# A change to a kernel

A Trainium2 kernel in raw Bass. Each change is traced through the code before it is run; then its result is given, and at the end why.

## The inputs

From the reference program:

~~~python
kernel_name = 'mk_conv_seq_d4_conv_nchw256_r2_39f99b'
~~~

The reference program's inputs, by name, type and shape:

~~~text
x: float32 [32, 128, 32, 32]
L0_conv_weight: float32 [4, 4, 32]
L0_conv_bias: float32 [4, 32]
L1_conv_ln_w: float32 [128]
L1_conv_ln_b: float32 [128]
L1_conv_W_in: float32 [512, 128]
L1_conv_conv_w: float32 [256, 4]
L1_conv_conv_b: float32 [256]
L1_conv_W_x: float32 [40, 256]
L1_conv_W_dt: float32 [256, 8]
L1_conv_b_dt: float32 [256]
L1_conv_A_log: float32 [256, 16]
L1_conv_Dp: float32 [256]
L1_conv_W_out: float32 [128, 256]
L2_conv_Wq: float32 [128, 128]
L2_conv_bq: float32 [128]
L2_conv_Wk: float32 [128, 128]
L2_conv_bk: float32 [128]
L2_conv_Wv: float32 [128, 128]
L2_conv_bv: float32 [128]
L2_conv_gamma: float32 [1]
L3_conv_theta_w: float32 [64, 128]
L3_conv_phi_w: float32 [64, 128]
L3_conv_conv_w: float32 [128, 128]
L3_conv_gamma: float32 [128]
L3_conv_beta: float32 [128]
~~~

## The kernel

This version passes the check below. Parts that the changes do not touch are left out, as marked.

~~~python
from contextlib import ExitStack
import concourse.bass as bass
from concourse import mybir
NB, C, HH, WW = 32, 128, 32, 32
L = HH * WW
F = C // 4
DI = 2 * C
NH = DI // C
NS = 16
KC = 4
DR = C // 16
# ... lines 12 to 21 stand in the diff
GL = GT * 128
EPS0, EPS_LN, EPS_BN = 1e-5, 1e-5, 1e-5
def build(nc, x, w0, b0, ln_w, ln_b, w_in, conv_w, conv_b, w_x, w_dt, b_dt, a_log, dp, w_out,
# ... lines 25 to 29 left out
    ctx = ExitStack()
# ... lines 31 to 52 stand in the diff
        w_k_t = sb("w_k_t", [128, C])
        w_v_t = sb("w_v_t", [128, C])
# ... lines 55 to 58 left out
        dp_diag = sb("dp_diag", [128, NH, 128])
        cvec = sb("cvec", [128, 32])
        neg_a = sb("neg_a", [128, NH, NS])
# ... lines 62 to 65 left out
        c_wb = cvec[:, 26:30]
        sums = sb("sums", [128, NB])
        gram = sb("gram", [128, 128])
# ... lines 69 to 80 left out
        xc = sb("xc", [128, NH, L])
# ... lines 82 to 100 stand in the diff
        ka = sb("ka", [128, L])
# ... lines 102 to 110 left out
        bst = sb("bst", [128, NB, NG // 2, 6])
# ... lines 112 to 125 stand in the diff
            return flat(t).rearrange("p (j n) -> p j n", j=TB)
        S = {}
        def s(name):
            if name not in S:
                S[name] = sem(name)
            return S[name]
# ... lines 132 to 139 stand in the diff
            s(f"fl{k}")
            s(f"out{k}")
# ... lines 142 to 152 stand in the diff
            scaled=NG // 2, out_ok=NG, bn_ok=NG // 2,
# ... lines 154 to 156 left out
        def wait(eng, name, b, k):
            value = b * PER[name] + k
            if isinstance(value, int) and value <= 0:
                return
            eng.wait_ge(S[name], value)
        def at(eng, name, value):
            if isinstance(value, int) and value <= 0:
# ... lines 164 to 172 stand in the diff
            (c_gam, gam.to_broadcast([128, 1])), (c_bng, bn_g), (c_bnb, bn_b), (c_cb, conv_b), (c_bdt, b_dt), (c_dp, dp),
# ... lines 174 to 177 left out
        TILE_AT = [6, 7, 11, 12, 13, 14, 15, 16]
        TILE_STEP = {16 * m + TILE_AT[t]: (m, t) for m in range(2) for t in range(TILES)}
        LATE = 4
        AT_C, AT_X, AT_Z, AT_P = 2, 5, 9, 11
        AT_R, AT_Q, AT_V = 3, 4, 6
        def cols(c):
            return slice(c * CH, (c + 1) * CH)
        mark = {}
        with nc.Block() as block:
            @block.gpsimd
            def _(pool):
                n = [0]
                def link(ins):
                    n[0] += 1
                    ins.then_inc(S["consts_made"], 1)
                    pool.wait_ge(S["consts_made"], n[0])
# ... lines 194 to 196 left out
                link(pool.memset(mask32[:, :], 0.0))
# ... lines 198 to 204 stand in the diff
                mark["consts"] = n[0]
                def front(fb, fc, r):
                    h = {AT_P + 3: 0, AT_P + 4: 1}.get(r)
                    if h is not None:
# ... lines 209 to 211 left out
                        pool.tensor_tensor(delta[:, h, cols(fc)], delta[:, h, cols(fc)], sp_l[:, h, :], ALU.add
                                           ).then_inc(S["delta_ok"], 1)
                        wait(pool, "delta_ok", fb, i)
                        wait(pool, "xc_ok", fb, i)
                        wait(pool, "x1_mm", fb - 1, fc + 1)
# ... lines 217 to 240 stand in the diff
                            if c == 0 and scan:
# ... lines 242 to 254 left out
            def _(dve):
# ... lines 256 to 258 left out
                dve.tensor_scalar(c_nshift, c_mean, -1.0 / L, None, ALU.mult).then_inc(S["mean0"], 1)
                n = [0]
                def link(ins, name="stats_chain"):
                    n[0] += 1
# ... lines 263 to 269 stand in the diff
                for h in range(NH):
# ... lines 271 to 273 left out
                def stat(m):
                    for q in range(2):
                        at(dve, "st_turned", 2 * m + q + 1)
                        at(dve, "st_gram", 2 * m + q - 1)
                        dve.tensor_copy(turned[q], psT[:, q, :]).then_inc(S["st_copied"], 1)
                stat(0)
                with dve.Fori(1, NB) as m:
# ... lines 281 to 287 stand in the diff
                link(dve.reduce_sum(dcov[:, 4:5], sums[:, :], AX))
# ... lines 289 to 291 left out
                dve.wait_ge(S["pe_setup"], 2)
# ... lines 293 to 337 left out
                dve.wait_ge(S["pe_setup"], 3)
                link(dve.tensor_copy(wcol[:, :], psT[:, 1, 0:4]))
                for i in range(4):
# ... lines 341 to 349 stand in the diff
                link(dve.tensor_copy(c_cc, psT[:, 1, 0:1]))
                mark["m0_done"] = n[0]
                def front(fb, fc, r):
                    for h, t in {AT_X + 1: [(0, 1), (0, 2)], AT_X + 3: [(0, 3), (1, 1)],
                                 AT_X + 4: [(1, 2), (1, 3)]}.get(r, []):
                        wait(dve, "tap0", fb, NH * fc + h + 1)
                        wait(dve, "conv", fb, (KC - 1) * (NH * fc + h) + t - 1)
# ... lines 357 to 406 stand in the diff
                        m, t = TILE_STEP[o - 1]
                        i = TILES * m + t
                        sl = i % 2
                        rs = i % (2 * GT)
                        wait(dve, "p_ok", a, i + 1)
                        wait(dve, "av_mm", a, i // GT - 1)
                        dve.reciprocal(rinv[:, rs:rs + 1], rsum[:, sl:sl + 1]).then_inc(S["rinv_ok"], 1)
# ... lines 414 to 448 left out
                def image(b, scan, more, att, late):
                    for c in range(NCH):
                        for r in range(NS):
                            k = NS * c + r
# ... lines 453 to 461 stand in the diff
                                rows(*front_of)
# ... lines 463 to 475 stand in the diff
                                front(*front_of, r)
# ... lines 477 to 504 left out
                        dve.tensor_tensor(fbuf[k], fbuf[k], xbuf[k], ALU.add).then_inc(S["fsum"], 1)
# ... lines 506 to 509 left out
            def _(act):
# ... lines 511 to 530 left out
                def front(fb, fc, r):
# ... lines 532 to 536 left out
                    if r == AT_C + 2:
# ... lines 538 to 540 left out
                        act.activation(rstd[:, :], lnv[:, :], ACT.Exp, scale=-0.5).then_inc(S["rs_ok"], 1)
                    if r == AT_X:
                        for h in range(NH):
                            wait(act, "xi_mm", fb, 2 * fc + h + 1)
                            lo = KC - 1 + fc * CH
                            act.activation(xi[:, h, lo:lo + CH], psT[:, h, :], ACT.Identity, bias=c_wb[:, h:h + 1]
# ... lines 547 to 553 stand in the diff
                    if r == AT_Z:
                        for h in range(NH):
                            wait(act, "conv", fb, (KC - 1) * (NH * fc + h + 1))
                            act.activation(xc[:, h, cols(fc)], xc[:, h, cols(fc)], ACT.Silu).then_inc(S["xc_ok"], 1)
                        for h in range(NH):
                            wait(act, "z_mm", fb, 2 * fc + h + 1)
                            act.activation(sz[:, h, cols(fc)], psT[:, h, :], ACT.Silu, bias=c_wb[:, NH + h:NH + h + 1]
# ... lines 561 to 568 stand in the diff
                        act.activation(sp_e[:, h, :], psT[:, h, :], ACT.Abs, bias=c_bdt[:, h:h + 1]
# ... lines 570 to 572 left out
                    if r in (AT_P + 2, AT_P + 3):
                        h = r - AT_P - 2
                        wait(act, "sp_abs", fb, 2 * fc + h + 1)
# ... lines 576 to 596 stand in the diff
                        i = TILES * m + t
                        for q in range(2):
                            wait(act, "turn", a, 2 * i + q + 1)
                            if t % GT == 0:
                                wait(act, "av_mm", a, i // GT - 1)
# ... lines 602 to 627 left out
                def spread(a, o):
                    if o - 3 in TILE_STEP and TILE_STEP[o - 3][1] % GT == GT - 1:
                        m, t = TILE_STEP[o - 3]
                        i = NG // 2 * m + t // GT
# ... lines 632 to 638 stand in the diff
                            k = NS * c + r
                            now = [(b - 1, k)] if att else []
                            if late and k < LATE:
                                now.append((b - 2, 2 * NS + k))
# ... lines 643 to 650 stand in the diff
                                if r == 1:
# ... lines 652 to 657 stand in the diff
                                spread(a, o)
                            if att and k == AT_R:
                                residual(b - 1, 1)
                            if scan and k == NS + AT_R:
# ... lines 662 to 669 stand in the diff
                            for a, o in now:
                                numer(a, o)
                            if front_of and r == AT_P:
                                front(*front_of, r)
# ... lines 674 to 680 stand in the diff
                with act.Fori(2, NB - 1) as b:
# ... lines 682 to 704 left out
            def _(pe):
                def mm(dst, lhsT, rhs, start=True, stop=True):
                    return pe.matmul(dst, lhsT, rhs, start=start, stop=stop)
                def wide(dst, lhsT, rhs, rows=128):
                    for c in range(NCH):
                        last = mm(dst[0:rows, c, :], lhsT, rhs[:, c * CH:(c + 1) * CH])
                    return last
# ... lines 712 to 718 stand in the diff
                    at(pe, "st_copied", 2 * (m - 1) + q + 1)
                    for j in range(4):
                        last = pe.transpose(psT[:, q, 128 * j:128 * j + 128],
                                            centred[k][:, (4 * q + j) * 128:(4 * q + j + 1) * 128], ident[:, :])
                    last.then_inc(S["st_turned"], 1)
                def st_gram(m, q, start=False, stop=False):
# ... lines 725 to 731 stand in the diff
                        st_turn(m + 1, 1 - k, q)
# ... lines 733 to 744 left out
                last.then_inc(S["pe_setup"], 1)
                pe.wait_ge(S["stats_chain"], mark["mixed"])
                for k in range(4):
# ... lines 748 to 755 stand in the diff
                pe.wait_ge(S["stats_chain"], mark["m0_done"])
                def front(what, fb, fc, att):
# ... lines 758 to 763 left out
                    if what == "gates":
# ... lines 765 to 768 left out
                        for h in range(NH):
                            mm(psT[:, h, :], w_in_t[:, DI + C * h:DI + C * h + C], xn[:, :]).then_inc(S["z_mm"], 1)
                    if what == "steps":
# ... lines 772 to 778 stand in the diff
                        if att:
                            wait(pe, "p_ok", *att["tile7"])
                        mm(psE[:, 0, :], avg[:, :], sq[:, :]).then_inc(S["var_mm"], 1)
                    if what == "inner":
# ... lines 783 to 785 left out
                        for h in range(NH):
                            mm(psT[:, h, :], w_in_t[:, C * h:C * h + C], xn[:, :]).then_inc(S["xi_mm"], 1)
                    if what == "rows":
                        wait(pe, "xc_ok", fb, 2 * fc + 2)
# ... lines 790 to 823 stand in the diff
                    mm(psE[:, 1, :], m0[:, :], xres[:, cols(ch)], stop=False)
                    for h in range(NH):
                        last = mm(psE[:, 1, :], w_out_t[:, h, :], g[:, h, cols(ch)], start=False, stop=(h == NH - 1))
                    last.then_inc(S["x1_mm"], 1)
                def energy(a, m, t, front, scan):
                    i = TILES * m + t
                    queries = (qa, x2)[m]
                    if t == 0:
# ... lines 832 to 835 left out
# ... lines 836 to 842 stand in the diff
                        last = mm(psE[:, c, :], queries[:, 128 * t:128 * t + 128], ka[:, cols(c)])
                    last.then_inc(S["e_mm"], 1)
# ... lines 845 to 871 left out
                def project(a, m, c, front, other):
# ... lines 873 to 883 left out
                    if m == 0:
# ... lines 885 to 889 left out
                        if c == NCH - 1:
                            last.then_inc(S["q_mm"], 1)
                def project_values(a, m, front):
# ... lines 893 to 896 left out
                    for j in range(TB):
# ... lines 898 to 919 stand in the diff
                    for c in range(NCH):
# ... lines 921 to 931 left out
                        for r in range(NS):
# ... lines 933 to 937 left out
                            def work(names):
                                for what in names.split():
                                    if what in FRONT:
                                        if front_of:
# ... lines 942 to 950 stand in the diff
                                    elif what == "residual":
                                        if att and c == 0:
                                            residual(b - 1, 1, front_of, (b - 2, 16) if late else None)
                                        if scan and c == 1:
                                            residual(b, 0, front_of, (b - 1, 8) if att else None)
                                    elif what in ("project0", "project1"):
                                        if att:
                                            project(b - 1, c, int(what == "project1"), front_of, late if c == 0 else scan)
                                    elif what == "project_values":
                                        if att:
                                            project_values(b - 1, c, front_of)
                                    for a, o in now:
                                        if what == "energy" and o in TILE_STEP:
                                            energy(a, *TILE_STEP[o], front_of, scan)
# ... lines 965 to 984 stand in the diff
# ... lines 985 to 989 left out
            def _(sp):
# ... lines 991 to 1002 left out
                def load_x(b):
                    sp.dma_start(xin[:, :], x[bass.ds(b, 1), :, :].rearrange("a c l -> c (a l)")).then_inc(S["x_in"], 16)
# ... lines 1005 to 1011 stand in the diff
                                     ).then_inc(S["f_out"], 16)
                    if att and scan:
                        wait(sp, "x1_mm", b - 1, 2)
                        load_residual(b, 1)
# ... lines 1016 to 1021 stand in the diff
                            load_residual(b + 1, 0)
                    if att:
# ... lines 1024 to 1029 stand in the diff
                    for k in range(SLOTS):
                        at(sp, f"out{k}", 16 * i)
                        sp.dma_start(fbuf[k], images(f_dram, i, k)).then_inc(S[f"fl{k}"], 16)
                        sp.dma_start(xbuf[k], images(x2_dram, i, k)).then_inc(S[f"fl{k}"], 16)
# ... lines 1034 to 1039 stand in the diff
                    image(b, True, True, True, True)
                image(NB - 1, True, False, True, True)
                wait(sp, "x1_mm", NB, 0)
# ... lines 1043 to 1068 left out
        w_in=np.asarray(L1_conv_W_in).T, conv_w=halves(L1_conv_conv_w), conv_b=halves(L1_conv_conv_b)[:, :, 0],
        w_x=halves(np.asarray(L1_conv_W_x).T), w_dt=np.asarray(L1_conv_W_dt).T, b_dt=halves(L1_conv_b_dt)[:, :, 0],
        a_log=halves(L1_conv_A_log), dp=halves(L1_conv_Dp)[:, :, 0], w_out=halves(np.asarray(L1_conv_W_out).T),
        w_q=np.asarray(L2_conv_Wq).T, b_q=col(L2_conv_bq), w_k=np.asarray(L2_conv_Wk).T, b_k=col(L2_conv_bk),
# ... lines 1073 to 1083 left out
~~~

## The check

Each version is built for the chip and then run in the instruction-level simulator with its race detector on. The run must end, and the outputs must be finite and agree with the reference within bounds. A version can fail by a data race, a semaphore race, a deadlock, NaN or inf, wrong values, a read of memory that it has not written, or a refusal by the build. The simulator fills memory that was never written with NaN and refuses most reads of bytes that still belong to an earlier tile. The race detector takes semaphore waits and drains, with what follows from them, as order. Queue order serves between TensorE's matmuls and transposes, except in the row-tile case below; on another engine it does not order a compute instruction's write after an earlier compute instruction's read, whatever the distance. It also counts as data races, when nothing orders them, two engines on one PSUM bank and 32-partition quadrant, reads included; two matmuls from different row tiles of one tiling mode into one bank and quadrant; and two Pool instructions in which different Q7 cores both read or both write the same 16 partitions, the cores being counted from each operand's start partition. A wait on an engine's compute instruction covers its earlier compute instructions. Most reads of SBUF or PSUM bytes last written under another tensor's name are refused, padding included.

## Change 1, to the kernel above

~~~diff
--- before.py
+++ after.py
@@ -12,10 +12,12 @@
 CH = 512
 NCH = L // CH
 BCR = 2 * NS
-NROW = 3 * BCR
+PAIRS = NS // 2
 TB = L // 128
 HD = C // 2
-STEPS = NCH * NS
+STEPS = NCH * NH * PAIRS
+RING = 4
+ADDS = 4
 TILES = TB
 GT = 2
 NG = 2 * TILES // GT
@@ -31,22 +33,22 @@
     with ctx:
         def sb(name, shape, dt=fp32):
             return ctx.enter_context(nc.sbuf_tensor(name, shape, dt))
-        def pb(name, shape):
+        def ps(name, shape):
             return ctx.enter_context(nc.psum_tensor(name, shape, fp32))
         def sem(name):
             return ctx.enter_context(nc.semaphore(name))
         x2_dram = nc.dram_tensor("x2_scratch", [NB, C, L], fp32).ap()
+        bc_dram = nc.dram_tensor("bc_scratch", [NCH, PAIRS, 4 * CH], fp32).ap()
         f_dram = nc.dram_tensor("f_scratch", [NB, C, L], fp32).ap()
         ident = sb("ident", [128, 128])
         mask32 = sb("mask32", [128, 32])
-        sel = sb("sel", [128, BCR, 128], bf16)
         cent = sb("cent", [128, 128])
         avg = sb("avg", [128, 128])
         m0 = sb("m0", [128, 128])
         m0_rows = sb("m0_rows", [128, 128])
         m0c = sb("m0c", [128, 128])
         w_in_t = sb("w_in_t", [128, 2 * DI])
-        w_x_t = sb("w_x_t", [128, NH, NROW + DR])
+        w_x_t = sb("w_x_t", [128, NH, BCR + DR])
         w_dt_t = sb("w_dt_t", [128, DI])
         w_out_t = sb("w_out_t", [128, NH, C])
         w_q_t = sb("w_q_t", [128, C])
@@ -82,19 +84,16 @@
         sz = sb("sz", [128, NH, L])
         sp_e = sb("sp_e", [128, NH, CH])
         sp_l = sb("sp_l", [128, NH, CH])
-        rem = sb("rem", [128, 2, CH])
         dts = sb("dts", [128, CH])
         delta = sb("delta", [128, NH, L])
         du = sb("du", [128, NH, L])
-        bc = sb("bc", [128, L], bf16)
-        mid = sb("mid", [128, CH], bf16)
-        da = sb("da", [128, 2, NH, CH])
-        dbu = sb("dbu", [128, 2, NH, CH])
-        hs = sb("hs", [128, 2, NH, CH])
-        hlast = sb("hlast", [128, NS, NH])
-        cs = sb("cs", [128, 2, CH])
-        pa = sb("pa", [128, 2, NH, CH])
-        pc = sb("pc", [128, NH, CH])
+        rows_out = sb("rows_out", [BCR, CH])
+        rows_all = sb("rows_all", [128, RING, 4, CH])
+        da = sb("da", [128, 2, 2, CH])
+        hs = sb("hs", [128, 2, 2, CH])
+        hlast = sb("hlast", [128, NH, NS])
+        pa = sb("pa", [128, 2, 2, CH])
+        pb = sb("pb", [128, ADDS, CH])
         x1 = sb("x1", [128, L])
         x1g = sb("x1g", [128, L])
         qa = sb("qa", [128, L])
@@ -112,14 +111,16 @@
         mv = sb("mv", [128, 2])
         g = du
         fbuf = [t[:, :, :] for t in (delta, xc)] + [t[:, :, :, :].rearrange("p a h n -> p a (h n)") for t in (hs, da)]
-        xbuf = [t[:, :, :] for t in (du, sz)] + [t[:, :, :, :].rearrange("p a h n -> p a (h n)") for t in (pa, dbu)]
+        xbuf = [t[:, :, :] for t in (du, sz)] + [pa[:, :, :, :].rearrange("p a h n -> p a (h n)"),
+                                                 rows_all[:, 0, :, :].rearrange("p (a h) n -> p a (h n)", a=2)]
         SLOTS = len(fbuf)
         ROUNDS = NB // (2 * SLOTS)
-        psE = pb("psE", [128, 2, CH])
-        psY = pb("psY", [128, NH, CH])
-        psR = pb("psR", [128, CH])
-        psT = pb("psT", [128, 2, CH])
-        psA = pb("psA", [128, CH])
+        psE = ps("psE", [128, 2, CH])
+        psY = ps("psY", [128, CH])
+        psU = ps("psU", [128, CH])
+        psD = ps("psD", [128, CH])
+        psT = ps("psT", [128, 2, CH])
+        psA = ps("psA", [128, CH])
         def flat(t):
             return t[:, :, :].rearrange("p a n -> p (a n)")
         def split(t):
@@ -132,8 +133,10 @@
         for name in ("weights_in", "consts_made", "setup_chain", "mean0", "stats_chain", "stats_act",
                      "st_centred", "st_turned", "st_copied", "st_gram",
                      "x_in", "xr_in0", "xr_in1", "x2_out", "f_out", "fin_chain", "fin_act", "pe_setup",
-                     "fscaled", "fsum"):
+                     "fscaled", "fsum", "rows_stored"):
             s(name)
+        for k in range(RING):
+            s(f"rl{k}")
         for k in range(4):
             s(f"xl{k}")
         for k in range(SLOTS):
@@ -142,11 +145,11 @@
         PER = dict(
             cent_mm=NCH, xcen_ok=NCH, sq_ok=NCH, var_mm=NCH, lnv_ok=NCH, rs_ok=NCH, xn_ok=NCH,
             xi_mm=2 * NCH, xi_ok=2 * NCH, tap0=2 * NCH, conv=2 * (KC - 1) * NCH, z_mm=2 * NCH, z_ok=2 * NCH, xc_ok=2 * NCH,
-            dbl_mm=NCH, dt_ok=NCH, hi_ok=NCH, r1_ok=NCH, midb_ok=NCH, mid_ok=NCH, r2_ok=NCH, low_ok=NCH,
+            dbl_mm=NCH, dt_ok=NCH, rows_ok=NCH,
             dpre_mm=2 * NCH, sp_abs=2 * NCH, sp_relu=2 * NCH, sp_exp=2 * NCH, sp_ln=2 * NCH,
             delta_ok=2 * NCH, du_ok=2 * NCH,
-            b_mm=STEPS, c_mm=STEPS, dbu_ok=STEPS, c_ok=STEPS, da_ok=2 * STEPS, h_ok=2 * STEPS,
-            hlast_ok=NS, prod=STEPS, pair=STEPS // 2, pair_mm=STEPS // 2, g_ok=NCH,
+            u_ok=2 * NCH, dbu_ok=2 * STEPS, da_ok=2 * STEPS, h_ok=2 * STEPS,
+            hlast_ok=STEPS // 2, prod=STEPS, pair=STEPS, pair_mm=STEPS, g_ok=2 * NCH,
             x1_mm=NCH, x1_ok=NCH, x1g_ok=NCH,
             rb_ok=NG, q_mm=1, k_mm=2, v_mm=2, q_ok=1, k_ok=2, v_ok=2,
             e_mm=16, nm_ok=16, p_ok=16, turn=32, pt_ok=32, rinv_ok=16, av_mm=NG,
@@ -164,9 +167,11 @@
                 return
             eng.wait_ge(S[name], value)
         PARAMS = [
-            (w_in_t[:, :], w_in), (w_x_t[:, :, 0:BCR], w_x[:, :, DR:]), (w_x_t[:, :, BCR:2 * BCR], w_x[:, :, DR:]),
-            (w_x_t[:, :, 2 * BCR:NROW], w_x[:, :, DR:]), (w_x_t[:, :, NROW:], w_x[:, :, 0:DR]),
-            (w_dt_t[NROW:NROW + DR, :], w_dt), (w_out_t[:, :, :], w_out), (w_q_t[:, :], w_q), (w_k_t[:, :], w_k),
+            (w_in_t[:, :], w_in), (w_x_t[:, :, BCR:], w_x[:, :, 0:DR]),
+            *((w_x_t[:, h, 0:BCR].rearrange("p (q s j) -> p s q j", s=2, j=2)[:, s_, :, :],
+               w_x[:, h, DR + NS * s_:DR + NS * s_ + NS].rearrange("p (q j) -> p q j", j=2))
+              for h in range(NH) for s_ in range(2)),
+            (w_dt_t[BCR:BCR + DR, :], w_dt), (w_out_t[:, :, :], w_out), (w_q_t[:, :], w_q), (w_k_t[:, :], w_k),
             (w_v_t[:, :], w_v), (th_r[:, :], th_w), (ph_r[:, :], ph_w), (cv_t[:, :], cv_w),
             (neg_a[:, :, :], a_log), (taps[:, :, :], conv_w), (w0s[:, :, :], w0),
             (c_b0, b0), (c_lnw, ln_w), (c_lnb, ln_b), (c_bq, b_q), (c_bk, b_k), (c_bv, b_v),
@@ -198,7 +203,6 @@
                 for q in range(4):
                     link(pool.affine_select(out=mask32[:, :], in_=mask32[:, :], compare_op=ALU.not_equal, fill=1.0,
                                             base=-32 * q, pattern=[[-1, 32]], channel_multiplier=1))
-                link(pool.tensor_copy(sel[:, :, :], mask32[:, :].unsqueeze(2).to_broadcast([128, BCR, 128])))
                 link(pool.memset(avg[:, :], 1.0 / C))
                 link(pool.tensor_tensor(cent[:, :], ident[:, :], avg[:, :], ALU.subtract))
                 link(pool.memset(xi[:, :, 0:KC - 1], 0.0))
@@ -217,24 +221,19 @@
                         pool.tensor_tensor(du[:, h, cols(fc)], delta[:, h, cols(fc)], xc[:, h, cols(fc)], ALU.mult
                                            ).then_inc(S["du_ok"], 1)
                 def products(b, k):
-                    pair, sl = k // 2, k % 2
+                    sl, slot = k % 2, k % RING
+                    h, q = divmod(k % NS, PAIRS)
                     wait(pool, "h_ok", b, 2 * k + 2)
-                    wait(pool, "c_ok", b, k + 1)
-                    c_all = cs[:, sl, :].unsqueeze(1).to_broadcast([128, NH, CH])
-                    if k % 2 == 0:
-                        wait(pool, "pair_mm", b, pair - 1)
-                        pool.tensor_tensor(pa[:, pair % 2, :, :], hs[:, sl, :, :], c_all, ALU.mult
-                                           ).then_inc(S["prod"], 1)
-                    else:
-                        wait(pool, "pair", b, pair)
-                        pool.tensor_tensor(pc[:, :, :], hs[:, sl, :, :], c_all, ALU.mult
-                                           ).then_inc(S["prod"], 1)
+                    wait(pool, "pair", b, k - 1)
+                    at(pool, f"rl{slot}", (b * (STEPS // RING) + k // RING + 1) * 16)
+                    pool.tensor_tensor(pa[:, sl, :, :], hs[:, sl, :, :], rows_all[:, slot, 2:4, :], ALU.mult
+                                       ).then_inc(S["prod"], 1)
                     if k < NS:
-                        pool.tensor_copy(hlast[:, k, :], hs[:, sl, :, CH - 1]).then_inc(S["hlast_ok"], 1)
-                    if k % 2 == 1:
-                        wait(pool, "prod", b, k + 1)
-                        pool.tensor_tensor(pa[:, pair % 2, :, :], pa[:, pair % 2, :, :], pc[:, :, :], ALU.add
-                                           ).then_inc(S["pair"], 1)
+                        pool.tensor_copy(hlast[:, h, 2 * q:2 * q + 2], hs[:, sl, :, CH - 1]).then_inc(S["hlast_ok"], 1)
+                    wait(pool, "prod", b, k + 1)
+                    wait(pool, "pair_mm", b, k - ADDS + 1)
+                    pool.tensor_tensor(pb[:, k % ADDS, :], pa[:, sl, 0, :], pa[:, sl, 1, :], ALU.add
+                                       ).then_inc(S["pair"], 1)
                 def image(b, scan, more):
                     for c in range(NCH):
                         for r in range(NS):
@@ -263,7 +262,7 @@
                     ins.then_inc(S[name], 1)
                     dve.wait_ge(S[name], n[0])
                 dve.wait_ge(S["pe_setup"], 1)
-                link(dve.tensor_copy(c_wb, psY[:, 0, 0:4]))
+                link(dve.tensor_copy(c_wb, psY[:, 0:4]))
                 link(dve.tensor_scalar(tp_t[:, :], psA[:, 0:C], float(C) ** -0.5, None, ALU.mult))
                 link(dve.tensor_scalar(w_in_t[:, :], w_in_t[:, :], c_lnw, None, ALU.mult))
                 link(dve.tensor_scalar(neg_a[:, :, :], neg_a[:, :, :], -1.0, None, ALU.mult))
@@ -281,7 +280,7 @@
                     stat(m)
                 dve.wait_ge(S["st_gram"], 2 * NB)
                 dve.wait_ge(S["st_centred"], NB)
-                link(dve.tensor_copy(gram[:, :], psR[:, 0:128]))
+                link(dve.tensor_copy(gram[:, :], psD[:, 0:128]))
                 for j in range(4):
                     link(dve.tensor_tensor(gram[:, 32 * j:32 * j + 32], gram[:, 32 * j:32 * j + 32], mask32[:, :], ALU.mult))
                     link(dve.reduce_sum(dcov[:, j:j + 1], gram[:, 32 * j:32 * j + 32], AX))
@@ -341,9 +340,9 @@
                     link(dve.tensor_scalar(m0[:, 32 * i:32 * i + 32], mask32[:, :], wcol[:, i:i + 1], None, ALU.mult))
                 mark["m0"] = n[0]
                 dve.wait_ge(S["pe_setup"], 4)
-                link(dve.tensor_tensor(c_c0, c_b0, psY[:, 0, 0:1], ALU.subtract))
+                link(dve.tensor_tensor(c_c0, c_b0, psY[:, 0:1], ALU.subtract))
                 link(dve.tensor_tensor(c_c0g, c_c0, c_gbv, ALU.add))
-                link(dve.tensor_copy(m0_rows[:, :], psY[:, 1, 0:128]))
+                link(dve.tensor_copy(m0_rows[:, :], psU[:, 0:128]))
                 mark["m0_rows"] = n[0]
                 dve.wait_ge(S["pe_setup"], 5)
                 link(dve.tensor_copy(m0c[:, :], psT[:, 0, 0:128]))
@@ -357,50 +356,37 @@
                         dve.scalar_tensor_tensor(out=xc[:, h, cols(fc)], in0=xi[:, h, fc * CH + t:fc * CH + t + CH],
                                                  scalar=taps[:, h, t:t + 1], in1=xc[:, h, cols(fc)],
                                                  op0=ALU.mult, op1=ALU.add).then_inc(S["conv"], 1)
-                    if r == AT_Z + 2:
-                        wait(dve, "r1_ok", fb, fc + 1)
-                        dve.tensor_copy(mid[2 * BCR:NROW, :], rem[2 * BCR:NROW, 0, :]).then_inc(S["mid_ok"], 1)
-                    if r == AT_Z + 3:
-                        wait(dve, "mid_ok", fb, fc + 1)
-                        dve.tensor_tensor(rem[2 * BCR:NROW, 1, :], rem[2 * BCR:NROW, 0, :], mid[2 * BCR:NROW, :],
-                                          ALU.subtract).then_inc(S["r2_ok"], 1)
-                    if r == AT_Z + 4:
-                        wait(dve, "r2_ok", fb, fc + 1)
-                        dve.tensor_copy(bc[2 * BCR:NROW, cols(fc)], rem[2 * BCR:NROW, 1, :]).then_inc(S["low_ok"], 1)
                 def normed(fb, fc):
                     wait(dve, "rs_ok", fb, fc + 1)
                     wait(dve, "xcen_ok", fb, fc + 1)
                     dve.tensor_tensor(xn[:, :], xcen[:, :], rstd[:, :], ALU.mult).then_inc(S["xn_ok"], 1)
                 def rows(fb, fc):
                     wait(dve, "dbl_mm", fb, fc + 1)
-                    dve.tensor_copy(dts[NROW:NROW + DR, :], psE[NROW:NROW + DR, 0, :]).then_inc(S["dt_ok"], 1)
-                    wait(dve, "hi_ok", fb, fc + 1)
-                    dve.tensor_tensor(rem[0:NROW, 0, :], psE[0:NROW, 0, :], bc[0:NROW, cols(fc)], ALU.subtract
-                                      ).then_inc(S["r1_ok"], 1)
-                def inputs(b, k):
-                    ch, sl = k // NS, k % 2
-                    wait(dve, "b_mm", b, k + 1)
-                    if k % NS == 0:
-                        wait(dve, "du_ok", b, NH * (ch + 1))
-                    wait(dve, "h_ok", b, 2 * (k - 1))
-                    dve.tensor_tensor(dbu[:, sl, :, :], psR[:, :].unsqueeze(1).to_broadcast([128, NH, CH]),
-                                      du[:, :, cols(ch)], ALU.mult).then_inc(S["dbu_ok"], 1)
-                def scans(b, k):
-                    ch, n_ = divmod(k, NS)
-                    sl = k % 2
-                    wait(dve, "prod", b, k - 1)
-                    wait(dve, "hlast_ok", b, min(k - 1, NS))
-                    if ch:
-                        wait(dve, "hlast_ok", b, n_ + 1)
-                    wait(dve, "dbu_ok", b, k + 1)
-                    for h in range(NH):
-                        wait(dve, "da_ok", b, 2 * k + h + 1)
-                        dve.tensor_tensor_scan(hs[:, sl, h, :], da[:, sl, h, :], dbu[:, sl, h, :],
-                                               hlast[:, n_, h:h + 1] if ch else 0.0, ALU.mult, ALU.add
-                                               ).then_inc(S["h_ok"], 1)
-                def gate(b, ch):
-                    wait(dve, "pair_mm", b, NS // 2 * (ch + 1))
-                    dve.tensor_tensor(g[:, :, cols(ch)], psY[:, :, :], sz[:, :, cols(ch)], ALU.mult
+                    dve.tensor_copy(dts[BCR:BCR + DR, :], psE[BCR:BCR + DR, 0, :]).then_inc(S["dt_ok"], 1)
+                def scans(b, k, j):
+                    ch, r = divmod(k, NS)
+                    h, q = divmod(r, PAIRS)
+                    sl, slot = k % 2, k % RING
+                    if q == 0 and j == 0:
+                        wait(dve, "du_ok", b, NH * ch + h + 1)
+                        wait(dve, "dbu_ok", b, 2 * k)
+                        dve.tensor_copy(psU[:, :], du[:, h, cols(ch)]).then_inc(S["u_ok"], 1)
+                        wait(dve, "u_ok", b, NH * ch + h + 1)
+                    if j == 0:
+                        at(dve, f"rl{slot}", (b * (STEPS // RING) + k // RING + 1) * 16)
+                        wait(dve, "prod", b, k - 1)
+                        wait(dve, "hlast_ok", b, min(k - 1, NS))
+                    wait(dve, "h_ok", b, 2 * k + j)
+                    dve.tensor_tensor(psD[:, :], rows_all[:, slot, j, :], psU[:, :], ALU.mult).then_inc(S["dbu_ok"], 1)
+                    wait(dve, "dbu_ok", b, 2 * k + j + 1)
+                    wait(dve, "da_ok", b, 2 * k + j + 1)
+                    n_ = 2 * q + j
+                    dve.tensor_tensor_scan(hs[:, sl, j, :], da[:, sl, j, :], psD[:, :],
+                                           hlast[:, h, n_:n_ + 1] if ch else 0.0, ALU.mult, ALU.add
+                                           ).then_inc(S["h_ok"], 1)
+                def gate(b, ch, h):
+                    wait(dve, "pair_mm", b, NS * ch + PAIRS * (h + 1))
+                    dve.tensor_tensor(g[:, h, cols(ch)], psY[:, :], sz[:, h, cols(ch)], ALU.mult
                                       ).then_inc(S["g_ok"], 1)
                 def normalise(a, o):
                     if o - 1 in TILE_STEP:
@@ -453,9 +439,9 @@
                             now = [(b - 1, k)] if att else []
                             if late and k < LATE:
                                 now.append((b - 2, 2 * NS + k))
+                            front_of = (b, 1) if c == 0 and scan else (b + 1, 0) if c == 1 and more else None
                             if scan:
-                                inputs(b, k)
-                            front_of = (b, 1) if c == 0 and scan else (b + 1, 0) if c == 1 and more else None
+                                scans(b, k, 0)
                             if front_of and r == AT_C + 3:
                                 normed(*front_of)
                             if front_of and r == AT_Z + 2:
@@ -463,13 +449,15 @@
                             for a, o in now:
                                 normalise(a, o)
                             if att and k == 2:
-                                gate(b - 1, 1)
+                                gate(b - 1, 1, 1)
                             if scan and k == NS + 2:
-                                gate(b, 0)
+                                gate(b, 0, 1)
+                            if scan and r == PAIRS + 2:
+                                gate(b, c, 0)
                             if front_of and r == AT_Z:
                                 front(*front_of, r)
                             if scan:
-                                scans(b, k)
+                                scans(b, k, 1)
                             if att and k == AT_Q + 1:
                                 query(b - 1)
                             if front_of and r != AT_Z:
@@ -547,7 +535,7 @@
                                            ).then_inc(S["xi_ok"], 1)
                     if r in (AT_X, AT_X + 1):
                         h = r - AT_X
-                        wait(act, "pair_mm", fb - 1, NS // 2 * (fc + 1))
+                        wait(act, "pair_mm", fb - 1, NS * (fc + 1))
                         wait(act, "xi_ok", fb, 2 * fc + h + 1)
                         act.activation(xc[:, h, cols(fc)], xi[:, h, fc * CH:fc * CH + CH], ACT.Identity,
                                        bias=c_cb[:, h:h + 1], scale=taps[:, h, 0:1]).then_inc(S["tap0"], 1)
@@ -561,8 +549,8 @@
                                            ).then_inc(S["z_ok"], 1)
                     if r == AT_Z + 1:
                         wait(act, "dbl_mm", fb, fc + 1)
-                        act.activation(bc[0:NROW, cols(fc)], psE[0:NROW, 0, :], ACT.Copy).then_inc(S["hi_ok"], 1)
-                        act.preload_act_table_set("natural_log_exp_and_others")
+                        at(act, "rows_stored", (fb * NCH + fc) * 16)
+                        act.activation(rows_out[:, :], psE[0:BCR, 0, :], ACT.Copy).then_inc(S["rows_ok"], 1)
                     if r in (AT_P, AT_P + 1):
                         h = r - AT_P
                         wait(act, "dpre_mm", fb, 2 * fc + h + 1)
@@ -576,21 +564,15 @@
                         act.activation(sp_e[:, h, :], sp_e[:, h, :], ACT.Exp, scale=-1.0).then_inc(S["sp_exp"], 1)
                         wait(act, "sp_exp", fb, 2 * fc + h + 1)
                         act.activation(sp_l[:, h, :], sp_e[:, h, :], ACT.Ln, bias=1.0).then_inc(S["sp_ln"], 1)
-                def middle(fb, fc):
-                    wait(act, "r1_ok", fb, fc + 1)
-                    act.activation(bc[BCR:2 * BCR, cols(fc)], rem[BCR:2 * BCR, 0, :], ACT.Copy).then_inc(S["midb_ok"], 1)
                 def decay(b, k):
-                    ch, n = divmod(k, NS)
-                    for h in range(NH):
-                        if n == 0:
-                            wait(act, "delta_ok", b, NH * ch + h + 1)
-                        wait(act, "h_ok", b, 2 * (k - 2) + h + 1)
-                        act.activation(da[:, k % 2, h, :], delta[:, h, cols(ch)], ACT.Exp,
-                                       scale=neg_a[:, h, n:n + 1]).then_inc(S["da_ok"], 1)
-                def c_row(b, k):
-                    wait(act, "c_mm", b, k + 1)
-                    wait(act, "prod", b, k - 1)
-                    act.activation(cs[:, k % 2, :], psR[:, :], ACT.Copy).then_inc(S["c_ok"], 1)
+                    ch, r = divmod(k, NS)
+                    h, q = divmod(r, PAIRS)
+                    if q == 0:
+                        wait(act, "delta_ok", b, NH * ch + h + 1)
+                    for j in range(2):
+                        wait(act, "h_ok", b, 2 * (k - 2) + j + 1)
+                        act.activation(da[:, k % 2, j, :], delta[:, h, cols(ch)], ACT.Exp,
+                                       scale=neg_a[:, h, 2 * q + j:2 * q + j + 1]).then_inc(S["da_ok"], 1)
                 def turned_out(a, o):
                     if o - 1 in TILE_STEP:
                         m, t = TILE_STEP[o - 1]
@@ -632,7 +614,7 @@
                         wait(act, "av_mm", a, i + 1)
                         wait(act, "out_ok", a, i)
                         act.activation(rb[:, :], psA[:, GL:2 * GL], ACT.Copy).then_inc(S["rb_ok"], 1)
-                BEFORE_DECAY = (AT_C + 2, AT_Z + 1, AT_P + 1)
+                BEFORE_DECAY = (AT_C + 2, AT_P + 1)
                 def image(b, scan, more, att, late):
                     for c in range(NCH):
                         for r in range(NS):
@@ -643,8 +625,6 @@
                             front_of = (b, 1) if c == 0 and scan else (b + 1, 0) if c == 1 and more else None
                             if att and r == AT_Q + 1:
                                 key(b - 1, c)
-                            if scan:
-                                c_row(b, k)
                             if att and r == AT_V + 1:
                                 value(b - 1, c)
                             for a, o in now:
@@ -652,6 +632,8 @@
                                     turned_out(a, o)
                             if front_of and r in BEFORE_DECAY:
                                 front(*front_of, r)
+                            if front_of and r == AT_Z + 1:
+                                act.preload_act_table_set("natural_log_exp_and_others")
                             if scan and (k < STEPS - 1 or more):
                                 decay(*((b, k + 1) if k < STEPS - 1 else (b + 1, 0)))
                             for a, o in now:
@@ -662,8 +644,6 @@
                                 residual(b, 0)
                             if front_of and r not in BEFORE_DECAY and r != AT_P:
                                 front(*front_of, r)
-                            if front_of and r == AT_Z + 2:
-                                middle(*front_of)
                             for a, o in now:
                                 if r != 1:
                                     turned_out(a, o)
@@ -674,7 +654,7 @@
                 for r in range(NS):
                     front(0, 0, r)
                     if r == AT_Z + 1:
-                        middle(0, 0)
+                        act.preload_act_table_set("natural_log_exp_and_others")
                 decay(0, 0)
                 image(0, True, True, False, False)
                 image(1, True, True, True, False)
@@ -712,7 +692,7 @@
                 pe.wait_ge(S["weights_in"], 16 * len(PARAMS))
                 pe.wait_ge(S["consts_made"], mark["consts"])
                 for e in range(4):
-                    last = mm(psY[:, 0, e:e + 1], w_in_t[:, 128 * e:128 * e + 128], c_lnb)
+                    last = mm(psY[:, e:e + 1], w_in_t[:, 128 * e:128 * e + 128], c_lnb)
                 mm(psA[:, 0:C], ph_r[:, :], th_r[:, :]).then_inc(S["pe_setup"], 1)
                 def st_turn(m, k, q):
                     at(pe, "st_centred", m + 1)
@@ -725,7 +705,7 @@
                     at(pe, "st_copied", 2 * m + q + 1)
                     for j in range(4):
                         blk = turned[q][:, 128 * j:128 * j + 128]
-                        last = mm(psR[:, 0:128], blk, blk, start=start and j == 0, stop=stop and j == 3)
+                        last = mm(psD[:, 0:128], blk, blk, start=start and j == 0, stop=stop and j == 3)
                     last.then_inc(S["st_gram"], 1)
                 def stat(m, k, start=False):
                     for q in range(2):
@@ -748,8 +728,8 @@
                     last = mm(psT[32 * k:32 * k + 32, 1, 0:4], ident[0:32, 0:32], q0[:, 52 + 4 * k:56 + 4 * k])
                 last.then_inc(S["pe_setup"], 1)
                 pe.wait_ge(S["stats_chain"], mark["m0"])
-                pe.transpose(psY[:, 1, 0:128], m0[:, :], ident[:, :])
-                mm(psY[:, 0, 0:1], m0[:, :], c_mean).then_inc(S["pe_setup"], 1)
+                pe.transpose(psU[:, 0:128], m0[:, :], ident[:, :])
+                mm(psY[:, 0:1], m0[:, :], c_mean).then_inc(S["pe_setup"], 1)
                 pe.wait_ge(S["stats_chain"], mark["m0_rows"])
                 mm(psT[:, 0, 0:128], m0_rows[:, :], cent[:, :])
                 mm(psT[:, 1, 0:1], cent[:, :], c_c0).then_inc(S["pe_setup"], 1)
@@ -772,7 +752,7 @@
                         wait(pe, "dt_ok", fb, fc + 1)
                         wait(pe, "z_ok", fb, 2 * fc + 2)
                         for h in range(NH):
-                            mm(psT[:, h, :], w_dt_t[NROW:NROW + DR, C * h:C * h + C], dts[NROW:NROW + DR, :]
+                            mm(psT[:, h, :], w_dt_t[BCR:BCR + DR, C * h:C * h + C], dts[BCR:BCR + DR, :]
                                ).then_inc(S["dpre_mm"], 1)
                     if what == "variance":
                         wait(pe, "sq_ok", fb, fc + 1)
@@ -790,34 +770,21 @@
                         if att:
                             wait(pe, "p_ok", *att["tile1"])
                         for h in range(NH):
-                            last = mm(psE[0:NROW + DR, 0, :], w_x_t[:, h, :], xc[:, h, cols(fc)],
+                            last = mm(psE[0:BCR + DR, 0, :], w_x_t[:, h, :], xc[:, h, cols(fc)],
                                       start=(h == 0), stop=(h == NH - 1))
                         last.then_inc(S["dbl_mm"], 1)
-                def b_row(b, k):
-                    ch, n_ = divmod(k, NS)
-                    if n_ == 0:
-                        wait(pe, "low_ok", b, ch + 1)
-                        wait(pe, "midb_ok", b, ch + 1)
-                    wait(pe, "c_ok", b, k)
-                    mm(psR[:, :], sel[0:NROW, n_, :], bc[0:NROW, cols(ch)]).then_inc(S["b_mm"], 1)
-                def c_row(b, k):
-                    ch, n_ = divmod(k, NS)
-                    wait(pe, "dbu_ok", b, k + 1)
-                    mm(psR[:, :], sel[0:NROW, NS + n_, :], bc[0:NROW, cols(ch)]).then_inc(S["c_mm"], 1)
                 def sum_states(b, k):
-                    pr, h = k // 2 - 1, k % 2
-                    ch, q = divmod(pr, NS // 2)
-                    if q == 0 and h == 0:
-                        wait(pe, "g_ok", b, ch)
-                    wait(pe, "pair", b, pr + 1)
-                    last = mm(psY[:, h, :], ident[:, :], pa[:, pr % 2, h, :], start=(q == 0), stop=(q == NS // 2 - 1))
-                    if h == 1:
-                        last.then_inc(S["pair_mm"], 1)
+                    group, q = divmod(k, PAIRS)
+                    if q == 0:
+                        wait(pe, "g_ok", b, group)
+                    wait(pe, "pair", b, k + 1)
+                    mm(psY[:, :], ident[:, :], pb[:, k % ADDS, :], start=(q == 0), stop=(q == PAIRS - 1)
+                       ).then_inc(S["pair_mm"], 1)
                 def skip_term(b, ch, h):
                     wait(pe, "xc_ok", b, NH * ch + h + 1)
-                    mm(psY[:, h, :], dp_diag[:, h, :], xc[:, h, cols(ch)], start=False, stop=False)
+                    mm(psY[:, :], dp_diag[:, h, :], xc[:, h, cols(ch)], start=False, stop=False)
                 def residual(b, ch, front, late):
-                    wait(pe, "g_ok", b, ch + 1)
+                    wait(pe, "g_ok", b, NH * (ch + 1))
                     at(pe, f"xr_in{ch}", 16 * (b + 1))
                     if late:
                         wait(pe, "p_ok", *late)
@@ -836,7 +803,7 @@
                         if m == 1 and scan:
                             wait(pe, "x1g_ok", a + 1, 1)
                     if t == 2 and front:
-                        for name in ("hi_ok", "dt_ok", "r1_ok"):
+                        for name in ("rows_ok", "dt_ok"):
                             wait(pe, name, front[0], front[1] + 1)
                     wait(pe, "p_ok", a, i)
                     for c in range(NCH):
@@ -898,22 +865,22 @@
                         last = mm(split(psT)[:, j, :], src[:, 128 * j:128 * j + 128], w[:, :])
                     last.then_inc(S["v_mm"], 1)
                 ORDER = [
-                    ("weigh", "energy", "turn add"),
-                    ("weigh", "turn", "add"),
-                    ("centre", "weigh", "weigh_rest add"),
-                    ("", "residual", "add variance"),
-                    ("", "project0", "add project1"),
-                    ("", "add", "inner"),
-                    ("", "energy", "project_values add"),
-                    ("", "energy", "turn add"),
-                    ("", "skip0", "turn add"),
-                    ("gates", "add", "weigh"),
-                    ("weigh", "rows", "add"),
-                    ("", "add energy", "steps"),
-                    ("", "energy", "turn skip1 add"),
-                    ("", "energy", "turn add"),
-                    ("weigh", "energy", "turn add"),
-                    ("weigh", "energy", "turn add"),
+                    "energy turn add weigh0",
+                    "weigh1 turn add",
+                    "centre weigh0 weigh1 add",
+                    "residual add variance",
+                    "project0 add project1",
+                    "add inner",
+                    "energy project_values add",
+                    "energy turn add",
+                    "skip0 turn add",
+                    "gates add weigh0",
+                    "weigh1 rows add",
+                    "add energy steps",
+                    "energy turn skip1 add",
+                    "energy turn add",
+                    "energy turn add weigh0",
+                    "weigh1 energy turn add",
                 ]
                 FRONT = ("centre", "variance", "inner", "gates", "rows", "steps")
                 def image(b, scan, more, att, late):
@@ -942,9 +909,9 @@
                                             front(what, *front_of, need)
                                     elif what == "add":
                                         if scan and k >= 2:
-                                            sum_states(b, k)
+                                            sum_states(b, k - 2)
                                         elif att and k < 2:
-                                            sum_states(b - 1, STEPS + k)
+                                            sum_states(b - 1, STEPS + k - 2)
                                     elif what in ("skip0", "skip1"):
                                         if scan:
                                             skip_term(b, c, int(what == "skip1"))
@@ -965,20 +932,12 @@
                                         if what == "turn" and o - 1 in TILE_STEP:
                                             turn(a, *TILE_STEP[o - 1], front_of)
                                         for half in range(2):
-                                            last_tile = o - 2 - (half if what == "weigh" else 0)
-                                            if (what == "weigh" or what == "weigh_rest" and half) and last_tile in TILE_STEP and TILE_STEP[last_tile][1] % GT == GT - 1:
+                                            last_tile = o - 2 - (half if r != 2 else 0)
+                                            if what == f"weigh{half}" and last_tile in TILE_STEP and TILE_STEP[last_tile][1] % GT == GT - 1:
                                                 values(a, *TILE_STEP[last_tile], half)
-                            before, between, after = ORDER[r]
-                            work(before)
-                            if scan:
-                                c_row(b, k)
-                            work(between)
-                            if scan and (k < STEPS - 1 or more):
-                                b_row(*((b, k + 1) if k < STEPS - 1 else (b + 1, 0)))
-                            work(after)
+                            work(ORDER[r])
                 for what in FRONT:
                     front(what, 0, 0, None)
-                b_row(0, 0)
                 image(0, True, True, False, False)
                 image(1, True, True, True, False)
                 with pe.Fori(2, NB - 1) as b:
@@ -1005,7 +964,28 @@
                 def load_residual(b, c):
                     sp.dma_start(xres[:, cols(c)], x[bass.ds(b, 1), :, cols(c)].rearrange("a c l -> c (a l)")
                                  ).then_inc(S[f"xr_in{c}"], 16)
+                def store_rows(b, ch):
+                    wait(sp, "rows_ok", b, ch + 1)
+                    sp.dma_start(bc_dram[ch, :, :].rearrange("q (s n) -> (q s) n", s=4), rows_out[:, :]
+                                 ).then_inc(S["rows_stored"], 16)
+                def load_rows(b, k):
+                    ch, r = divmod(k, NS)
+                    free = b * STEPS + k - RING + 1
+                    if r == 0:
+                        at(sp, "rows_stored", (b * NCH + ch + 1) * 16)
+                        free = (b * RING + 1) * (STEPS // RING) + k - RING + 1 - STEPS // RING
+                    at(sp, "prod", free)
+                    q = r % PAIRS
+                    sp.dma_start(rows_all[:, k % RING, :, :].rearrange("p s n -> p (s n)"),
+                                 bc_dram[ch, q:q + 1, :].to_broadcast([128, 4 * CH])).then_inc(S[f"rl{k % RING}"], 16)
                 def image(b, scan, more, att, late):
+                    def ahead(first, last):
+                        for k in range(first, last + 1):
+                            if scan and k < STEPS:
+                                load_rows(b, k)
+                            elif scan and more:
+                                load_rows(b + 1, k - STEPS)
+                    ahead(3, 8)
                     if late:
                         wait(sp, "bn_ok", b - 2, NG // 2)
                         sp.dma_start(f_dram[bass.ds(b - 2, 1), :, :].rearrange("a c l -> c (a l)"), fa[:, :]
@@ -1016,6 +996,10 @@
                     if more:
                         wait(sp, "cent_mm", b, 2)
                         load_x(b + 1)
+                    ahead(9, 14)
+                    if scan:
+                        store_rows(b, 1)
+                    ahead(15, 23)
                     if scan:
                         wait(sp, "x1_mm", b, 1)
                         if more:
@@ -1024,6 +1008,10 @@
                         wait(sp, "out_ok", b - 1, NG // 2)
                         sp.dma_start(x2_dram[bass.ds(b - 1, 1), :, :].rearrange("a c l -> c (a l)"), x2[:, :]
                                      ).then_inc(S["x2_out"], 16)
+                    ahead(24, 30)
+                    if more:
+                        store_rows(b + 1, 0)
+                    ahead(31, 34)
                 def images(dram, i, k):
                     return dram[bass.ds(2 * (i * SLOTS + k), 2), :, :].rearrange("a c l -> c a l")
                 def load_fin(i):
@@ -1034,6 +1022,9 @@
                 load_x(0)
                 load_residual(0, 0)
                 load_residual(0, 1)
+                store_rows(0, 0)
+                for k in range(3):
+                    load_rows(0, k)
                 image(0, True, True, False, False)
                 image(1, True, True, True, False)
                 with sp.Fori(2, NB - 1) as b:
~~~

### Trace

1. Hunks in order.
- Constants: NROW goes, PAIRS=8, STEPS=2·2·8=32, RING=4, ADDS=4.
- Allocations: `bc_dram` is new; `sel`, `rem`, `bc`, `mid`, `dbu`, `cs`, `pc` go; `rows_out`, `rows_all`, `pb` arrive; `da`, `hs`, `pa` become [slot, j]; `hlast` becomes [h, n].
- `xbuf` uses `pa` and `rows_all` slot 0. PSUM becomes psE 2, psY, psU, psD, psT 2, psA.
- Semaphores: `rows_stored`, `rl0..3`, new PER counts.
- PARAMS: w_x columns permuted.
- Pool: `products`. DVE: setup reads, `scans(j)`, `gate(h)`. ACT: rows copy, `decay`, moved preload. PE: `sum_states`, skip, ORDER, no row broadcasts. SP: row stores and ring loads.

2. Space. PSUM is 2+1+1+1+2+1=8 banks, all of them, and every matmul targets at most 512 fp32. SBUF loses 8 (sel)+4+2+1+8+4+4 KiB and 0.5 KiB of w_x_t, and gains 2+32+8 KiB: net 10.5 KiB. Too many allocations are left out for a total.

3. Row layout. Destination column is 4q+2s+j; its source is DR+16s+2q+j. Thus psE row 4q+2s+j holds B or C of state 2q+j. The store maps `(q s) n` to bc_dram[ch,q], and the load puts that in `rows_all[:, slot, 0:4]`. Scan reads index j (B), products read 2:4 (C), and decay uses state 2q+j. All agree. The dt rows sit at 32..39 in psE, dts and w_dt_t alike. ACT reads psE partitions 0..31 and DVE 32..39: different quadrants, no collision.

4. Can a ring load overwrite rows in use? Load k waits `prod` ≥ 32b+k-3, so products 0..k-4 are done, including the slot's previous tenant. The r==0 form gives (4b+1)·8+k-3-8 = 32b+k-3, the same. Product k-4 waited `h_ok` 2(k-4)+2, so both DVE reads are done too. k=3 in image 0 gives 0, no wait, and slot 3 is free. Each `rl` semaphore has one load in flight: the next follows `prod`, which follows both the Pool and the DVE wait. k=28 expects (8b+8)·16, and the next image's k=0 expects (8(b+1)+1)·16. No mixed increments.

5. DRAM scratch. Store (b,1) follows load 14, which waited prod 32b+11, so image b-1's chunk-1 loads were consumed. Store (b+1,0) follows load 30, which waited 32b+27, so chunk 0's loads were consumed. Each consumption itself waited the DMA semaphore. Reads follow `at(sp, "rows_stored", ...)` at r=0; later loads stand behind it on SP. `rows_out` is rewritten only after rows_stored (2fb+fc)·16, and the next store waits the new rows_ok, so stores never overlap.

6. Does SP stall the compute? Load 8 needs products 0..4. Then bn_ok, x1_mm and cent_mm need roughly steps 2 to 3, while rows through 8 are loaded. Store (b,1) needs ACT's step-10 copy, with loads through 14 issued; load 16 then waits that store. After load 23, x1_mm(b,1) and out_ok both need step 19. Store (b+1,0) needs step 26 with 30 loaded. Image b+1 gets 0..2 before its own `ahead(3, 8)`. No cycle appears.

7. DVE chain. At q=0, j=0, DVE waits dbu_ok 2k, then copies du to psU and waits u_ok. Each product waits h_ok 2k+j before replacing psD; the scan waits its dbu_ok. The multiply has one PSUM input, psU, and the scan one, psD; the Trainium skill's PSUM page allows at most one PSUM tensor input. Both PSUM outputs are fp32, and only DVE touches these two banks after setup. In setup, PE writes psD and psU and DVE reads them behind st_gram and pe_setup 4.

8. hs, hlast and da. For k=16 the scan waits hlast_ok 15 and reads entry r=0; for k=17 it waits 16. Slot k%2 of hs is replaced after prod k-1, so product k-2 is done, and after the matching hlast copy. decay(k) waits h_ok 2(k-2)+j+1 before refilling da. The counts 64, 64 and 16 per image match the PER entries.

9. pa and pb. pa[sl] at k waits pair k-1, covering the reader k-2. The add waits prod k+1. pb[k%4] waits pair_mm k-3, covering sum_states(k-4). PE waits pair k+1 before reading it.

10. psY is now one bank for both halves: do skip terms land in the right group? At r=8, skip0 comes after sums 0..5 and before sum 6: group h=0. At r=12, skip1 comes after sums 8 and 9: group h=1. Sum 8 at r=10 waits g_ok 1; DVE's gate at r=10 waits pair_mm 8, reached by PE at r=9. Before that gate, scans(10,0) needs prod 9, whose pb limits need only pair_mm 5. Sum 16 at k=18 waits g_ok 2, given by gate(b,0,1) there; gate(b-1,1,1) at k=2 precedes sum 0 likewise. The gate overwrites du[h] only after psU was copied from it, a copy whose u_ok DVE waited on.

11. ORDER. Tiles 1, 3, 5, 7 sit at o=7, 12, 14, 16; weigh0 at o-2 gives r=9, 14, 0, 2, and weigh1 at o-3 gives r=10, 15, 1, with r=2 taking both halves of tile 7. Every half is issued once, including the late k=2.

12. The removed `b_row` waited low_ok and midb_ok, which also ordered PE after readers of psE[:,0]. Is the next writer still ordered? energy at t==2 waits rows_ok and dt_ok. Without attention, variance at k=19 follows sums through 16, whose pair → prod → h_ok → da_ok chain reaches decays issued after the step-10 copy. In the prologue, variance at k=3 follows sum 0 at k=2, hence decay(0,0), issued after rows_out's copy; PE waited dt_ok itself in "steps". The centre matmul's destination is left out, so nothing is charged to it.

13. Reuse across images and at the end. ACT's tap0 waits pair_mm NS·(fc+1), which is 16 or 32, so decay, skip and product reads of that chunk are done. For the final pass, x1_mm of the last image stands behind g_ok, pair_mm, pair and prod, so `pa` and `rows_all` slot 0 have no reader left, and every ring load was waited on. Their reuse is under their own tensor names.

14. ACT order at r=10: the preload, decay(11), then the rows copy, which waits dbl_mm. PE's rows need xc_ok from ACT's step 9, whose convs are DVE steps up to 9. At r=12, abs waits dpre_mm, which needs DVE's dt copy at r=11, whose scan needs decay(11), already issued. No cycle.

15. No fault is established. The riskiest access is the ring DMA into rows_all, closed by `at(sp, "prod", free)` with `wait(pool, "h_ok", b, 2 * k + 2)`. Remaining doubts are the unsummable 10.5 KiB of growth and unprinted waits that relied on the removed broadcasts. The forecast is a pass.

Verdict before the run: it passes the check (chance of passing: 76 in 100).

### Result

The version passed the check. It also gave the right result on a Trainium2 chip.

## Why change 1 passed

A near version failed with a data race:

~~~text
RaceCondition: Single-core race (core 0)
WRITE(hs) without proper synchronization with prior op READ(hs) which is Pool instruction #65, but this WRITE is only synchronized with Pool instructions through #64.
Prior Instruction I-210 :  PL TensorCopy out=[dt.float32@hlast_set+28:[[32, 128], [1, 2]]] in=[dt.float32@hs_set+511:[[2048, 128], [512, 2]]]  update:S[hlast_ok]++1
[cut]
~~~

From that version to this one:

~~~diff
--- before.py
+++ after.py
@@ -376,5 +376,5 @@
                         at(dve, f"rl{slot}", (b * (STEPS // RING) + k // RING + 1) * 16)
                         wait(dve, "prod", b, k - 1)
-                        wait(dve, "hlast_ok", b, k - 1 if k < NS else r + 1)
+                        wait(dve, "hlast_ok", b, min(k - 1, NS))
                     wait(dve, "h_ok", b, 2 * k + j)
                     dve.tensor_tensor(psD[:, :], rows_all[:, slot, j, :], psU[:, :], ALU.mult).then_inc(S["dbu_ok"], 1)
~~~

The weakest place is the reuse of an `hs` slot at the chunk boundary. In `products`, Pool reads slot `sl` of `hs` twice while k < NS: first in the multiply that raises `prod`, then in the `hlast` copy that raises `hlast_ok`. `wait(dve, "prod", b, k - 1)` covers the multiply of product k-2 but not the copy queued behind it.

The near version's message shows the gap. Its copy writes `hlast_set+28`, that is h=1, q=6, and reads `hs_set+511`, slot 0: this is k=14. The unordered write is likely the scan of k=16, the next user of slot 0; the writing instruction is cut. That scan waits `prod` 15, whose last increment is the multiply of k=14, matching "only synchronized with Pool instructions through #64"; the copy is #65. The near line `k - 1 if k < NS else r + 1` asked `hlast_ok` for only 1 at k=16.

`min(k - 1, NS)` asks 15 at k=16 and 16 from k=17 on, so the copies of k=14 and k=15 are covered. In chunk 1 it is also never below r+1 (equal to it at k=31), so chunk 1 reads finished `hlast` entries. The deciding rule is the check's: a wait on an engine's compute instruction covers that instruction and its earlier compute instructions, not later ones.

The trace in hindsight. The forecast was right. Step 8 decided it: the scan waits `hlast_ok` 15 at k=16 and 16 at k=17, and so comes "after the matching hlast copy". Step 15 ranked the ring DMA as riskiest instead; the near run broke in `hs`.

Step 10, "need only pair_mm 5": `prod` 9 ends at product 8's multiply, and the last add before it, product 7's, needs pair_mm 4. Step 12, "sums through 16": at k=19 `residual add variance` has already issued sum 17.

Steps 7 and 12 rest partly on left-out lines. The pass settles the SBUF total left open in step 2 and the race doubt over the removed broadcasts for the simulator.

To carry over. When a buffer slot has two readers queued on Pool, check that the next writer's wait reaches the later one, at the first trips of a new chunk too, where a count indexed by the new chunk's step can fall below the slot's last reader.
